# A change to a kernel

A Trainium2 kernel in raw Bass. Each change is traced through the code before it is run; then its result is given, and at the end why.

## The inputs

The reference program's inputs, by name, type and shape:

~~~text
x: float32 [12500, 16]
src: int32 [412500]
dst: int32 [412500]
edge_attr_8: float32 [412500, 8]
edge_weight: float32 [412500]
L0_gnn_W1: float32 [32, 16]
L0_gnn_b1: float32 [32]
L0_gnn_W2: float32 [16, 32]
L0_gnn_b2: float32 [16]
L1_gnn_node_enc_w0: float32 [16, 64]
L1_gnn_node_enc_b0: float32 [64]
L1_gnn_node_enc_w1: float32 [64, 64]
L1_gnn_node_enc_b1: float32 [64]
L1_gnn_node_enc_g: float32 [64]
L1_gnn_node_enc_beta: float32 [64]
L1_gnn_edge_enc_w0: float32 [8, 64]
L1_gnn_edge_enc_b0: float32 [64]
L1_gnn_edge_enc_w1: float32 [64, 64]
L1_gnn_edge_enc_b1: float32 [64]
L1_gnn_edge_enc_g: float32 [64]
L1_gnn_edge_enc_beta: float32 [64]
L1_gnn_edge_blk_w0: float32 [2, 192, 64]
L1_gnn_edge_blk_b0: float32 [2, 64]
L1_gnn_edge_blk_w1: float32 [2, 64, 64]
L1_gnn_edge_blk_b1: float32 [2, 64]
L1_gnn_edge_blk_g: float32 [2, 64]
L1_gnn_edge_blk_beta: float32 [2, 64]
L1_gnn_node_blk_w0: float32 [2, 128, 64]
L1_gnn_node_blk_b0: float32 [2, 64]
L1_gnn_node_blk_w1: float32 [2, 64, 64]
L1_gnn_node_blk_b1: float32 [2, 64]
L1_gnn_node_blk_g: float32 [2, 64]
L1_gnn_node_blk_beta: float32 [2, 64]
L1_gnn_dec_w0: float32 [64, 64]
L1_gnn_dec_b0: float32 [64]
L1_gnn_dec_w1: float32 [64, 16]
L1_gnn_dec_b1: float32 [16]
~~~

## The kernel

This version passes the check below. Parts that the changes do not touch are left out, as marked.

~~~python
import concourse.bass as bass
from concourse import mybir
from contextlib import ExitStack
F32, I32, BF16 = mybir.dt.float32, mybir.dt.int32, mybir.dt.bfloat16
ACT = mybir.ActivationFunctionType
ALU = mybir.AluOpType
AX = mybir.AxisListType
N = 12500
E = 412500
C = 98
NP = 128 * C
G = 8
NIT = 404
# ... lines 14 to 19 stand in the diff
TILE_SLOT = [SLOT_TILE.index(t) for t in range(G)]
ENGINES = ("tensor", "vector", "scalar", "gpsimd", "sync")
def in_block(nc, progs):
    with nc.Block() as block:
        for e, go in progs.items():
            {"tensor": block.tensor, "vector": block.vector, "scalar": block.scalar,
             "gpsimd": block.gpsimd, "sync": block.sync}[e](go)
class Flow:
    def __init__(self, nc, kept):
        self.nc, self.kept = nc, kept
        self.q = {e: [] for e in ENGINES}
    def count(self, name, by):
        sem, n = self.kept[name] if name in self.kept else (self.kept["ctx"].enter_context(self.nc.semaphore(f"f_{name}")), 0)
        self.kept[name] = (sem, n + by)
        return self.kept[name]
    def op(self, e, fn, *toks):
        tok = self.count(e, 1)
        self.q[e].append((toks, fn, tok[0], 1))
        return tok
    def dma(self, e, name, fn, *toks):
        tok = self.count("d_" + name, 16)
        self.q[e].append((toks, fn, tok[0], 16))
        return tok
    def wait(self, e, *toks):
        self.q[e].append((toks, None, None, 0))
    def emit(self, e, eng):
        seen = {}
        for toks, fn, sem, inc in self.q[e]:
# ... lines 48 to 53 left out
    def run(self, warm):
        def prog(e):
            def go(eng):
                if e == "scalar":
                    warm(eng)
                self.emit(e, eng)
            return go
        in_block(self.nc, {e: prog(e) for e in ENGINES if self.q[e]})
def bc(ap, shape):
    return ap.to_broadcast(shape)
def build(nc, a, out):
    ctx = ExitStack()
    with ctx:
        def sbuf(c, name, shape, dt=F32):
            return c.enter_context(nc.sbuf_tensor(name, shape, dt))
        def dram(name, shape, dt=F32):
            return nc.dram_tensor(name, shape, dt, kind="Internal").ap()
# ... lines 71 to 77 stand in the diff
        same_d = dram("same_d", (NT,))
        chain_d = dram("chain_d", (NT,))
        xs_d = dram("xs_d", (NP, 16))
        ys_d = dram("ys_d", (NP, 16))
# ... lines 82 to 84 left out
        z_d = dram("z_d", (NIT, 128, 512))
        r_d = dram("r_d", (NIT, 128, 512))
        ps = [ctx.enter_context(nc.psum_tensor(f"ps{i}", [128, 512], F32)) for i in range(6)]
        psw = ctx.enter_context(nc.psum_tensor("psw", [128, 1024], F32))
        ident = sbuf(ctx, "ident", [128, 128])
        iow = sbuf(ctx, "iow", [128, 128])
# ... lines 91 to 93 left out
        dlT = sbuf(ctx, "dlT", [128, NT])
        gidx = sbuf(ctx, "gidx", [128, C], I32)
        lidx = sbuf(ctx, "lidx", [128, NB], I32)
        basei = sbuf(ctx, "basei", [1, NT], I32)
        xf = sbuf(ctx, "xf", [128, C, 16])
        dis = sbuf(ctx, "dis", [128, C])
        cnt = sbuf(ctx, "cnt", [128, C])
        e_w1 = [sbuf(ctx, f"e_w1_{i}", [128, 128]) for i in range(3)]
        e_b1 = [sbuf(ctx, f"e_b1_{i}", [3, 512], BF16) for i in range(3)]
# ... lines 103 to 115 left out
        e_g = [sbuf(ctx, f"e_g{i}", [128, 64]) for i in range(3)]
        e_be = [sbuf(ctx, f"e_be{i}", [128, 64]) for i in range(3)]
        d_w0 = sbuf(ctx, "d_w0", [64, 64])
        d_w1 = sbuf(ctx, "d_w1", [64, 16])
        d_b1 = sbuf(ctx, "d_b1", [1, 16])
        g_w1 = sbuf(ctx, "g_w1", [16, 32])
# ... lines 122 to 127 stand in the diff
            eng.tensor_scalar(t.bitcast(I32), v.bitcast(I32), 1, None, ALU.arith_shift_right)
            eng.drain()
            eng.tensor_scalar(y.bitcast(I32), t.bitcast(I32), -1.0, MAGIC, ALU.mult, ALU.add)
            for _ in range(3):
                eng.drain()
                eng.tensor_tensor(t, y, y, ALU.mult)
                eng.drain()
                eng.scalar_tensor_tensor(out=m, in0=t, scalar=-0.5, in1=v, op0=ALU.mult, op1=ALU.mult)
                eng.drain()
                last = eng.scalar_tensor_tensor(out=y, in0=m, scalar=1.5, in1=y, op0=ALU.add, op1=ALU.mult)
# ... lines 138 to 146 stand in the diff
            t0 = f.op("gpsimd", lambda e: e.memset(ident[:, :], 0.0))
            t_id = f.op("gpsimd", lambda e: e.affine_select(
                out=ident[:, :], in_=ident[:, :], compare_op=ALU.not_equal, fill=1.0, base=0,
                pattern=[[-1, 128]], channel_multiplier=1), t0)
            iowi = sbuf(c, "iowi", [128, 128], I32)
            iopi = sbuf(c, "iopi", [128, 1], I32)
            ioti = sbuf(c, "ioti", [128, NB], I32)
            ionn = sbuf(c, "ionn", [C, 128], I32)
            t1 = f.op("gpsimd", lambda e: e.iota(iowi[:, :], pattern=[[1, 128]], base=0, channel_multiplier=0))
# ... lines 156 to 194 stand in the diff
                                                            op0=ALU.mult, op1=ALU.add), t, t3)
            hii = sbuf(c, "hii", [128, NB], I32)
# ... lines 197 to 204 stand in the diff
            tt = f.op("vector", lambda e: e.tensor_copy(lof[:, :], loi[:, :]), tt)
            def per(ap, n):
# ... lines 207 to 214 left out
            cum = sbuf(c, "cum", [C, 128])
# ... lines 216 to 228 left out
            tm = f.op("gpsimd", lambda e: e.affine_select(out=tri[:, :], in_=tri[:, :], compare_op=ALU.is_gt, fill=0.0,
                                                          base=0, pattern=[[1, C]], channel_multiplier=-1), tm)
# ... lines 231 to 233 left out
            tx = f.op("vector", lambda e: e.tensor_tensor_scan(gf[:, :], one2[:, :], mx[:, :], 0.0, ALU.mult, ALU.max), t)
# ... lines 235 to 239 left out
                     if C + 1 <= 128 else None, t)
            p3 = f.op("tensor", lambda e: e.matmul(ps[3][0:C, 0:1], row2[0:1, 0:C], ones[0:1, 0:1], start=True, stop=True), t)
# ... lines 242 to 247 stand in the diff
            t = f.op("vector", lambda e: e.tensor_tensor(gi[:, :], nn[:, :], cum[:, :], ALU.add), t, t6)
            t = f.dma("sync", "gi", lambda e: e.dma_start(gi_d.rearrange("(p n) -> p n", p=C), gi[:, :]), t)
# ... lines 250 to 255 stand in the diff
                return v.rearrange("(o f) -> o f", o=1)
            w1t = [sbuf(c, f"w1t{i}", [128, 64]) for i in range(6)]
# ... lines 258 to 303 left out
            load(d_b1[:, :], rowv(a["L1_gnn_dec_b1"]))
            load(g_w1[:, :], a["w1t"])
# ... lines 306 to 312 stand in the diff
                return f.op("vector", lambda e: e.tensor_copy(dst[64:128, 64:128], src[64:128, :]), tok, z)
            def parts3(name, dst, rest, W, times, tok):
                for k in range(3):
                    part = sbuf(c, f"{name}_p{k}", [1, W * times], BF16)
# ... lines 317 to 320 left out
                    if k < 2:
                        left = sbuf(c, f"{name}_r{k}", [1, W])
                        tok = f.op("vector", lambda e, left=left, rest=rest, part=part: e.tensor_tensor(
                            left[:, :], rest[:, :], part[:, 0:W], ALU.subtract), t)
                        rest = left
            for i in range(6):
                t = f.op("vector", lambda e, i=i: e.reduce_sum(mm[i][:, :], w1t[i][:, :], axis=AX.X), tw)
                t2 = f.op("vector", lambda e, i=i: e.reduce_sum(mb[i][:, :], b1t[i][:, :], axis=AX.X), tw)
                t = f.op("vector", lambda e, i=i: e.tensor_scalar(mm[i][:, :], mm[i][:, :], 1.0 / 64, None, ALU.mult), t)
                t2 = f.op("vector", lambda e, i=i: e.tensor_scalar(mb[i][:, :], mb[i][:, :], 1.0 / 64, None, ALU.mult), t2)
                if i < 3:
                    t = f.op("vector", lambda e, i=i: e.tensor_scalar(w1t[i][:, :], w1t[i][:, :], mm[i][:, 0:1], None, ALU.subtract), t)
                    t2 = f.op("vector", lambda e, i=i: e.tensor_scalar(b1t[i][:, :], b1t[i][:, :], mb[i][:, 0:1], None, ALU.subtract), t2)
                    bdiag(e_w1[i], w1t[i], t)
                    parts3(f"e{i}", e_b1[i], b1t[i], 64, 8, t2)
                else:
                    f.op("vector", lambda e, i=i: e.tensor_scalar(n_w1[i - 3][:, :], w1t[i][0:64, :], mm[i][0:64, 0:1], None, ALU.subtract), t)
                    t2 = f.op("vector", lambda e, i=i: e.tensor_scalar(b1t[i][:, :], b1t[i][:, :], mb[i][:, 0:1], None, ALU.subtract), t2)
# ... lines 339 to 348 left out
                parts3(f"b{s}", bab[s], both, 128, 4, t)
            for i, (g, s) in enumerate([(0, 0), (0, 1), (1, 1)]):
# ... lines 351 to 358 stand in the diff
            with eng.Fori(3, NIT // 4) as i:
                for b in range(4):
                    step(i * 4 + b, i, b)
            for j in range(NIT, NIT + tail):
                step(j, j // 4, j % 4)
        def stage(j, off):
            return not isinstance(j, int) or 0 <= j - off < NIT
        def done(eng, sem, j, off):
            v = j - (off - 1)
            if not isinstance(v, int) or v > 0:
                eng.wait_ge(sem, v)
# ... lines 370 to 376 left out
        iow8 = bc(iow[:, :].rearrange("p (o e) -> p o e", o=1), [128, G, 128])
        def onehot(eng, P, j):
# ... lines 379 to 417 stand in the diff
            FS = (64 if mlp else 0) + (FG if ew2 is not None else 0)
            FM = FS - FG if ew2 is not None else 64
            SP_ = 128 if FS == 80 else FS
            seg_rows = seg_d.rearrange("w t f -> w (t f)")
            with ExitStack() as c:
                def many(name, shape, dt=F32, n=2):
                    return [sbuf(c, f"{tag}_{name}{b}", shape, dt) for b in range(n)]
                def sem(name):
                    return c.enter_context(nc.semaphore(f"{tag}_{name}"))
# ... lines 427 to 430 left out
                P = many("P", [128, G, 128])
                R = many("R", [128, G, FS])
                sg = many("sg", [128, G * FS])
                s_m = sems("mark")
                s_ix, s_g, s_so = sems("ix", 4), sems("g", 4), sems("so")
                v_p, p_seg, a_seg = sem("vp"), sem("pseg"), sem("aseg")
# ... lines 437 to 455 left out
                def sp(eng):
                    def step(j, i, b):
# ... lines 458 to 484 left out
                        if stage(j, L_ST):
# ... lines 486 to 488 left out
                            eng.dma_start(seg_rows[:, bass.ds((j - L_ST) * (G * FS), G * FS)], sg[k][:, :]).then_inc(s_so[k], 16)
# ... lines 490 to 495 left out
                    for k in range(2):
                        eng.wait_ge(s_so[k], 16 * (NIT // 2))
                        if zout is not None:
                            eng.wait_ge(s_ro[k], 16 * (NIT // 2))
                def pool(eng):
                    def step(j, i, b):
                        if stage(j, L_GA):
                            k = (b - L_GA) % 4
                            landed(eng, s_ix, 1, i, b, L_GA)
                            if expand:
                                done(eng, v_add, j, L_GA + 4)
                            if ew2 is not None:
                                done(eng, v_msg, j, L_GA + 4)
                            settle(eng, s_m[1])
                            for s in range(G):
                                eng.indirect_dma_start(out=gt[k][:, s, :], out_offset=None, in_=table[:, :],
                                                       in_offset=bass.IndirectOffsetOnAxis(ap=ix[k][:, s:s + 1], axis=0),
                                                       ).then_inc(s_g[k], 16)
                    drive(eng, step, L_GA)
                def dve(eng):
                    def step(j, i, b):
                        if stage(j, L_ADD) and expand:
# ... lines 518 to 521 left out
                            eng.tensor_tensor(Gs[k][:, :], pexp[k], gt[k4][:, :, :].rearrange("p s f -> p (s f)"),
                                              ALU.add).then_inc(v_add, 1)
                        if stage(j, L_LN):
                            k, k4 = (b - L_LN) % 2, (b - L_LN) % 4
                            done(eng, p_seg, j, L_LN + 2)
                            onehot(eng, P[k], j - L_LN).then_inc(v_p, 1)
                            if ew2 is not None:
                                landed(eng, s_g, G, i, b, L_LN)
                                eng.tensor_tensor(R[k][:, :, FM:FS], gt[k4][:, :, :],
                                                  bc(ew2[:, bass.ds((j - L_LN) * G, G)].rearrange("p (s o) -> p s o", o=1),
                                                     [128, G, FG]), ALU.mult).then_inc(v_msg, 1)
                            if mlp:
# ... lines 534 to 542 left out
                                eng.tensor_tensor(R[k][:, :, 0:64], ps[2 + k][:, :].rearrange("p (s f) -> p s f", s=G),
                                                  bc(yy[:, :].rearrange("p (s o) -> p s o", o=1), [128, G, 64]),
                                                  ALU.mult).then_inc(v_ln, 1)
                    drive(eng, step, L_LN)
                def act(eng):
                    warm(eng)
                    def step(j, i, b):
                        if stage(j, L_PT) and expand:
                            landed(eng, s_dl, 1, i, b, L_PT)
                            done(eng, a_pt, j, L_PT + 1)
                            eng.activation(ab[:, :], dl[(b - L_PT) % 2][:, :], ACT.Abs, bias=iop[:, 0:1]).then_inc(a_ab, 1)
# ... lines 554 to 571 left out
                        if stage(j, L_SEG):
# ... lines 573 to 575 left out
                            eng.activation(sg[k][:, :].rearrange("p (t f) -> p t f", t=G),
                                           psw[:, 0:G * SP_].rearrange("p (t f) -> p t f", t=G)[:, :, 0:FS],
                                           ACT.Copy).then_inc(a_seg, 1)
                            if zout is not None:
                                done(eng, p_rt, j, L_SEG)
                                landed(eng, s_ro, 1, i, b, L_SEG + 2)
                                eng.activation(rT[k][:, :], ps[5][:, :], ACT.Copy).then_inc(a_rt, 1)
                    drive(eng, step, L_SEG)
                def pe(eng):
                    def step(j, i, b):
# ... lines 586 to 594 left out
                        if stage(j, L_PRE) and mlp:
# ... lines 596 to 607 left out
                            last.then_inc(p_pre, 1)
                        if stage(j, L_SEG):
# ... lines 610 to 620 left out
                            last.then_inc(p_seg, 1)
                            if zout is not None:
# ... lines 623 to 631 left out
                                last.then_inc(p_rt, 1)
                        if stage(j, L_EXP) and expand:
# ... lines 634 to 641 left out
                            last.then_inc(p_b, 1)
                    drive(eng, step, L_SEG)
                in_block(nc, {"sync": sp, "gpsimd": pool, "vector": dve, "scalar": act, "tensor": pe})
        SUM_COLS = 20
        def node_sums(f, c, tag, seg_d, FS, agg, meanwhile=None):
# ... lines 647 to 650 left out
            K = sbuf(c, f"{tag}_K", [FS, NT])
# ... lines 652 to 682 left out
        def sums_of(tag, seg_d, FS, agg):
            with ExitStack() as c:
                f = Flow(nc, kept)
                toks = node_sums(f, c, tag, seg_d, FS, agg)
                f.wait("gpsimd", *toks[SUM_COLS - 1::SUM_COLS], toks[-1])
                f.run(warm)
        def skewed(groups):
            groups, live, end = list(groups), [], object()
            while groups or live:
                live += groups[:1]
                groups = groups[1:]
                live = [g for g in live if next(g, end) is not end]
        GROUPS = [(g, min(4, C - g)) for g in range(0, C, 4)]
        def all16(ap):
            return ap[:, :, :].rearrange("p c f -> p (c f)")
        def b16(v):
            return bc(v[:, :].rearrange("p (c o) -> p c o", o=1), [128, C, 16])
        def norm16(f, x, t1, st, tok):
            t = f.op("vector", lambda e: e.reduce_sum(st[0][:, :], x[:, :, :], axis=AX.X), tok)
            t = f.op("vector", lambda e: e.tensor_scalar(st[1][:, :], st[0][:, :], 1.0 / 16, None, ALU.mult), t)
            t = f.op("vector", lambda e: e.tensor_tensor(x[:, :, :], x[:, :, :], b16(st[1]), ALU.subtract), t)
            t = f.op("vector", lambda e: e.tensor_tensor(t1[:, :, :], x[:, :, :], x[:, :, :], ALU.mult), t)
            t = f.op("vector", lambda e: e.reduce_sum(st[0][:, :], t1[:, :, :], axis=AX.X), t)
            t = f.op("vector", lambda e: e.tensor_scalar(st[1][:, :], st[0][:, :], 1.0 / 16, EPS, ALU.mult, ALU.add), t)
            t = f.op("vector", lambda e: newton(e, st[2][:, :], st[1][:, :], st[0][:, :], st[3][:, :]), t)
            return f.op("vector", lambda e: e.tensor_tensor(x[:, :, :], x[:, :, :], b16(st[2]), ALU.mult), t)
        def some(*toks):
            return [t for t in toks if t is not None]
        def transposed(f, src, g, m, K, bank, dst, src_tok, bank_free, dst_free, by="scalar"):
            for i in range(m):
                p = f.op("tensor", lambda e, i=i: e.matmul(bank[0:K, 128 * i:128 * i + 128], src(g + i), ident[:, :],
                                                           start=True, stop=True), *some(src_tok, bank_free))
# ... lines 715 to 822 stand in the diff
                w1, b1 = n_w1[stage_i], n_b1[stage_i]
                F_ = {}
                if edges is not None:
                    agg = sbuf(c, f"{tag}_agg", [128, C, 64])
# ... lines 827 to 834 left out
                def group(n, g, m):
                    k = n % 2
                    W = 128 * m
# ... lines 838 to 919 left out
                if nxt is not None:
                    f.wait("sync", F_[("AB", 0)], F_[("AB", 1)])
                if dec:
                    st = [sbuf(c, f"{tag}_st{i}", [128, C]) for i in range(4)]
                    t1 = sbuf(c, f"{tag}_t1", [128, C, 16])
# ... lines 925 to 928 left out
                    t = f.dma("sync", "out", lambda e: e.dma_start(
                        out[full * C:N, :].rearrange("(o c) f -> o (c f)", o=1),
# ... lines 931 to 936 stand in the diff
        edge_loop("s1", 64, ta_d, seg64_d, mlp=(e_w1[2], e_b1[2]), expand=True, zsrc=(z_d, r_d), zws=(zw[1], zw[2]))
        node_phase("n1", 128, lambda i: NA[:, i, :], nb_w0[1], n_b0[2], 2, True, dec=True, edges=2)
def kernel(**inputs):
# ... lines 940 to 945 left out
    def padded(x, fill):
        return _np.concatenate([x, _np.full((pad,) + x.shape[1:], fill, x.dtype)])
    def slots(x):
        x = x.reshape(NIT, 2, 4, 128).transpose(3, 0, 2, 1)
# ... lines 950 to 956 stand in the diff
    arr["dst_s"] = slots(dst)
    arr["dst_t"] = dst.reshape(NT, 128)
    base, last = dst[0::128], dst[127::128]
    arr["base_n"], arr["last_n"] = base, last
    arr["base_s"] = base.reshape(NIT, 2, 4).transpose(0, 2, 1).reshape(NT)
# ... lines 962 to 968 stand in the diff
    arr["w1t"], arr["w2t"] = v.pop("L0_gnn_W1").T, v.pop("L0_gnn_W2").T
    arr.update(v)
# ... lines 971 to 980 left out
~~~

## The check

Each version is built for the chip and then run in the instruction-level simulator with its race detector on. The run must end, and the outputs must be finite and agree with the reference within bounds. A version can fail by a data race, a semaphore race, a deadlock, NaN or inf, wrong values, a read of memory that it has not written, or a refusal by the build. The simulator fills memory that was never written with NaN and refuses most reads of bytes that still belong to an earlier tile.

## Change 1, to the kernel above

~~~diff
--- before.py
+++ after.py
@@ -14,6 +14,7 @@
 NT = NIT * G
 NB = 26
 NTL = NT - (NB - 1) * 128
+TABW = 258
 EPS = 1e-5
 MAGIC = 1597463007.0
 SLOT_TILE = [(s // 2) + 4 * (s % 2) for s in range(G)]
@@ -71,7 +72,10 @@
         kept = {"ctx": ctx}
         dl_d = dram("dl_d", (NT * 128,), BF16)
         gi_d = dram("gi_d", (NP,), I32)
-        seg4_d = dram("seg4_d", (128, NT, 4))
+        ti_d = dram("ti_d", (NP,), I32)
+        tab_d = dram("tab_d", (NT, TABW))
+        run_d = dram("run_d", (2, NT))
+        car_d = dram("car_d", (2, NT))
         seg80_d = dram("seg80_d", (128, NT, 80))
         seg16_d = dram("seg16_d", (128, NT, 16))
         seg64_d = dram("seg64_d", (128, NT, 64))
@@ -122,6 +126,9 @@
         g_b1 = sbuf(ctx, "g_b1", [32, 1])
         g_w2 = sbuf(ctx, "g_w2", [32, 16])
         g_b2 = sbuf(ctx, "g_b2", [128, 16])
+        NA = sbuf(ctx, "NA", [128, C, 128])
+        tidx = sbuf(ctx, "tidx", [128, C], I32)
+        nodei = sbuf(ctx, "nodei", [128, C], I32)
         def warm(eng):
             eng.activation(wrm[:, 1:2], wrm[:, 0:1], ACT.Silu)
         def newton(eng, y, v, t, m):
@@ -138,9 +145,6 @@
             return last
         with ExitStack() as c:
             f = Flow(nc, kept)
-            wsem = "w"
-            def load(dst, src, *toks):
-                return f.dma("sync", wsem, lambda eng: eng.dma_start(dst, src), *toks)
             f.op("vector", lambda e: e.memset(wrm[:, :], 0.5))
             f.op("vector", lambda e: e.memset(ones[:, :], 1.0))
             f.op("vector", lambda e: e.memset(ones3[:, :], 1.0))
@@ -156,39 +160,23 @@
             t2 = f.op("gpsimd", lambda e: e.iota(iopi[:, :], pattern=[[0, 1]], base=0, channel_multiplier=-1))
             t3 = f.op("gpsimd", lambda e: e.iota(ioti[:, :], pattern=[[128, NB]], base=0, channel_multiplier=1))
             t4 = f.op("gpsimd", lambda e: e.iota(ionn[:, :], pattern=[[1, 128]], base=0, channel_multiplier=128))
+            f.op("gpsimd", lambda e: e.iota(nodei[:, :], pattern=[[1, C]], base=0, channel_multiplier=C))
             t_iow = f.op("vector", lambda e: e.tensor_copy(iow[:, :], iowi[:, :]), t1)
             f.op("vector", lambda e: e.tensor_copy(iop[:, :], iopi[:, :]), t2)
-            dsl = sbuf(c, "dsl", [128, NT], I32)
-            bsl = sbuf(c, "bsl", [128, NT], I32)
-            lsl = sbuf(c, "lsl", [128, NT], I32)
-            dnat = sbuf(c, "dnat", [101, 32, 128], I32)
-            dlb = sbuf(c, "dlb", [101, 32, 128], BF16)
             bpq = sbuf(c, "bpq", [128, NB], I32)
             lpq = sbuf(c, "lpq", [128, NB], I32)
             zrow = sbuf(c, "zrow", [128, 64])
-            ld = f.dma("sync", "i0", lambda e: e.dma_start(dsl[:, :], a["dst_s"]))
-            ld = f.dma("sync", "i0", lambda e: e.dma_start(bsl[:, :], a["base_s"].partition_broadcast(128)))
-            t = f.op("vector", lambda e: e.tensor_tensor(dlT[:, :], dsl[:, :], bsl[:, :], ALU.subtract), ld)
-            ld = f.dma("sync", "i1", lambda e: e.dma_start(dnat[:, :, :], a["dst_t"].rearrange("(p q) e -> p q e", p=101)))
-            td = f.op("vector", lambda e: e.tensor_tensor(
-                dlb[:, :, :], dnat[:, :, :], bc(dnat[:, :, 0:1], [101, 32, 128]), ALU.subtract), ld)
-            f.dma("sync", "st", lambda e: e.dma_start(dl_d.rearrange("(p n) -> p n", p=101),
-                                                      dlb[:, :, :].rearrange("p q e -> p (q e)")), td)
-            ld = f.dma("sync", "i2", lambda e: e.dma_start(bsl[:, :], a["base_n"].partition_broadcast(128)), t)
-            ld = f.dma("sync", "i2", lambda e: e.dma_start(lsl[:, :], a["last_n"].partition_broadcast(128)))
-            f.op("vector", lambda e: e.tensor_scalar(basei[:, :], bsl[0:1, :], 64.0, None, ALU.mult), ld)
-            same = sbuf(c, "same", [128, NT])
-            chain = sbuf(c, "chain", [128, NT])
-            sz = f.op("vector", lambda e: e.memset(same[:, 0:1], 0.0))
-            t = f.op("vector", lambda e: e.tensor_tensor(same[:, 1:NT], bsl[:, 1:NT], lsl[:, 0:NT - 1], ALU.is_equal), ld)
-            sg = f.op("vector", lambda e: e.tensor_tensor(dsl[:, :].bitcast(F32), bsl[:, :], lsl[:, :], ALU.is_equal), ld, t)
-            cz = f.op("vector", lambda e: e.memset(chain[:, 0:1], 0.0))
-            t5 = f.op("vector", lambda e: e.tensor_tensor(chain[:, 1:NT], same[:, 1:NT],
-                                                          dsl[:, 0:NT - 1].bitcast(F32), ALU.mult), sg, t)
-            f.dma("sync", "st", lambda e: e.dma_start(same_d.rearrange("(o n) -> o n", o=1), same[0:1, :]), t, sz)
-            f.dma("sync", "st", lambda e: e.dma_start(chain_d.rearrange("(o n) -> o n", o=1), chain[0:1, :]), t5, cz)
             ld = f.dma("sync", "i3", lambda e: e.dma_start(bpq[:, :], a["base_pq"]))
             ld = f.dma("sync", "i3", lambda e: e.dma_start(lpq[:, :], a["last_pq"]))
+            room = NA[:, :, :].rearrange("p c f -> p (c f)")
+            tab = room[0:101, 0:32 * TABW].rearrange("p (q e) -> p q e", e=TABW)
+            msk = room[0:101, 32 * TABW:32 * TABW + 4096].rearrange("p (q e) -> p q e", e=128)
+            dnat, wnat = tab[:, :, 0:128].bitcast(I32), tab[:, :, 128:256]
+            bn, ln = sbuf(c, "bn", [2, NT], I32), sbuf(c, "ln", [2, NT], I32)
+            ld_d = f.dma("sync", "i1", lambda e: e.dma_start(dnat, a["dst_t"].rearrange("(p q) e -> p q e", p=101)))
+            ld_w = f.dma("sync", "i2", lambda e: e.dma_start(wnat, a["ew_t"].rearrange("(p q) e -> p q e", p=101)))
+            f.dma("sync", "i0", lambda e: e.dma_start(bn[:, :], a["base_n"].partition_broadcast(2)))
+            ld_n = f.dma("sync", "i0", lambda e: e.dma_start(ln[:, :], a["last_n"].partition_broadcast(2)))
             lf = sbuf(c, "lf", [128, NB])
             t = f.op("vector", lambda e: e.tensor_tensor(lf[:, :], lpq[:, :], bpq[:, :], ALU.subtract), ld)
             f.op("vector", lambda e: e.scalar_tensor_tensor(out=lidx[:, :], in0=lf[:, :], scalar=float(NT), in1=ioti[:, :],
@@ -197,8 +185,8 @@
             loi = sbuf(c, "loi", [128, NB], I32)
             hif = sbuf(c, "hif", [128, NB])
             lof = sbuf(c, "lof", [128, NB])
-            ohh = sbuf(c, "ohh", [128, NB, 128])
-            ohl = sbuf(c, "ohl", [128, NB, 128])
+            ohh = sbuf(c, "ohh", [128, NB, 128], BF16)
+            ohl = sbuf(c, "ohl", [128, NB, 128], BF16)
             t = f.op("vector", lambda e: e.tensor_scalar(hii[:, :], bpq[:, :], 7, None, ALU.arith_shift_right), ld)
             tt = f.op("vector", lambda e: e.tensor_scalar(loi[:, :], bpq[:, :], 127, None, ALU.bitwise_and), ld)
             t = f.op("vector", lambda e: e.tensor_copy(hif[:, :], hii[:, :]), t)
@@ -242,6 +230,10 @@
             t = f.op("vector", lambda e: e.tensor_copy(col[:, 0:1], ps[1][0:C, 0:1]), p1)
             t5 = f.op("vector", lambda e: e.tensor_copy(col[:, 1:2], ps[3][0:C, 0:1]), p3)
             t6 = f.op("vector", lambda e: e.tensor_scalar(cum[:, :], cum[:, :], col[:, 0:1], -1.0, ALU.add, ALU.add), t, p1)
+            ti = sbuf(c, "ti", [C, 128], I32)
+            t = f.op("vector", lambda e: e.tensor_copy(ti[:, :], cum[:, :]), t6)
+            t = f.dma("sync", "ti", lambda e: e.dma_start(ti_d.rearrange("(p n) -> p n", p=C), ti[:, :]), t)
+            f.dma("sync", "st", lambda e: e.dma_start(tidx[:, :], ti_d.rearrange("(p n) -> p n", p=128)), t)
             t7 = f.op("vector", lambda e: e.tensor_scalar(mx[:, :], gf[:, :], col[:, 1:2], None, ALU.max), t5, p2)
             t = f.op("vector", lambda e: e.tensor_tensor(gf[:, :], nn[:, :], mx[:, :], ALU.subtract), t7)
             t = f.op("vector", lambda e: e.tensor_scalar(nn[:, :], gf[:, :], 127.0, float(NT), ALU.min, ALU.mult), t)
@@ -250,6 +242,94 @@
             f.dma("sync", "st", lambda e: e.dma_start(gidx[:, :], gi_d.rearrange("(p n) -> p n", p=128)), t)
             t = f.op("vector", lambda e: e.memset(zrow[:, :], 0.0))
             f.dma("sync", "st", lambda e: e.dma_start(tb_d[NP:NP + 128, :], zrow[:, :]), t)
+            lastd = bc(dnat[:, :, 127:128], [101, 32, 128])
+            cn, es = sbuf(c, "cn", [101, 32]), sbuf(c, "es", [101, 32])
+            crs = sbuf(c, "crs", [101, 2, 32])
+            same, chain, runs = [sbuf(c, n, [2, NT]) for n in ("same", "chain", "runs")]
+            t = f.op("vector", lambda e: e.tensor_tensor(msk, dnat, lastd, ALU.is_equal), ld_d)
+            t1 = f.op("vector", lambda e: e.reduce_sum(cn[:, :], msk, axis=AX.X), t)
+            f.dma("sync", "rn", lambda e: e.dma_start(run_d[1, :].rearrange("(p q) -> p q", p=101), cn[:, :]), t1)
+            t = f.op("vector", lambda e: e.tensor_tensor(msk, msk, wnat, ALU.mult), t1, ld_w)
+            t = f.op("vector", lambda e: e.reduce_sum(es[:, :], msk, axis=AX.X), t)
+            tr = f.dma("sync", "rn", lambda e: e.dma_start(run_d[0, :].rearrange("(p q) -> p q", p=101), es[:, :]), t)
+            tr = f.dma("sync", "rl", lambda e: e.dma_start(runs[:, :], run_d), tr)
+            tb = f.op("vector", lambda e: e.tensor_scalar(basei[:, :], bn[0:1, :], 64.0, None, ALU.mult), ld_n)
+            sz = f.op("vector", lambda e: e.memset(same[:, 0:1], 0.0))
+            t = f.op("vector", lambda e: e.tensor_tensor(same[:, 1:NT], bn[:, 1:NT], ln[:, 0:NT - 1], ALU.is_equal), ld_n)
+            one = ln[:, :].bitcast(F32)
+            sg = f.op("vector", lambda e: e.tensor_tensor(one, bn[:, :], ln[:, :], ALU.is_equal), t, tb)
+            cz = f.op("vector", lambda e: e.memset(chain[:, 0:1], 0.0))
+            t5 = f.op("vector", lambda e: e.tensor_tensor(chain[:, 1:NT], same[:, 1:NT], one[:, 0:NT - 1], ALU.mult), sg)
+            f.dma("sync", "st", lambda e: e.dma_start(same_d.rearrange("(o n) -> o n", o=1), same[0:1, :]), t, sz)
+            f.dma("sync", "st", lambda e: e.dma_start(chain_d.rearrange("(o n) -> o n", o=1), chain[0:1, :]), t5, cz)
+            into = bn[:, :].bitcast(F32)
+            z = f.op("vector", lambda e: e.memset(into[:, 0:1], 0.0), sg)
+            t = f.op("vector", lambda e: e.tensor_tensor(into[:, 1:NT], runs[:, 0:NT - 1], same[:, 1:NT], ALU.mult), tr, t, sg)
+            t = f.op("vector", lambda e: e.tensor_tensor_scan(runs[:, :], chain[:, :], into, 0.0, ALU.mult, ALU.add), t, z, t5, cz)
+            t = f.dma("sync", "cr", lambda e: e.dma_start(car_d, runs[:, :]), t)
+            t = f.dma("sync", "cl", lambda e: e.dma_start(crs[:, :, :], car_d.rearrange("f (p q) -> p f q", p=101)), t)
+            t = f.op("vector", lambda e: e.tensor_copy(tab[:, :, 256:258], crs[:, :, :].rearrange("p f q -> p q f")), t)
+            f.dma("sync", "st", lambda e: e.dma_start(tab_d.rearrange("(p q) e -> p q e", p=101), tab), t)
+            f.wait("sync", kept["d_st"])
+            f.run(lambda eng: None)
+        cg = ctx.enter_context(ExitStack())
+        ew = sbuf(cg, "ew", [128, NT])
+        ys = sbuf(cg, "ys", [128, C, 16])
+        with ExitStack() as c:
+            f = Flow(nc, kept)
+            queues = ["sync", "scalar"]
+            def load(dst, src, *toks):
+                queues.reverse()
+                return f.dma(queues[0], "w", lambda eng: eng.dma_start(dst, src), *toks)
+            dsl = sbuf(c, "dsl", [128, NT], I32)
+            bsl = sbuf(c, "bsl", [128, NT], I32)
+            dlb = room[0:101, 32 * TABW:32 * TABW + 2048].bitcast(BF16).rearrange("p (q e) -> p q e", e=128)
+            DC = 7
+            gd = [sbuf(c, f"gd{b}", [128, DC, TABW]) for b in range(3)]
+            hit = [sbuf(c, f"hit{b}", [128, DC, 128]) for b in range(2)]
+            dsum = sbuf(c, "dsum", [128, C])
+            add2 = [sbuf(c, f"add2{b}", [128, DC, 2]) for b in range(2)]
+            dg, nt1, nt2, y = [sbuf(c, f"dg{i}", [128, C]) for i in range(4)]
+            xs = ys
+            def degrees():
+                used = [None] * 3
+                for n, lo in enumerate(range(0, C, DC)):
+                    m, k = min(DC, C - lo), n % 3
+                    for q in range(m):
+                        t = f.dma("gpsimd", f"g{k}", lambda e, k=k, q=q, lo=lo: e.indirect_dma_start(
+                            out=gd[k][:, q, :], out_offset=None, in_=tab_d,
+                            in_offset=bass.IndirectOffsetOnAxis(ap=tidx[:, lo + q:lo + q + 1], axis=0)), *([used[k]] if used[k] else []))
+                    dst, wt = gd[k][:, 0:m, 0:128].bitcast(I32), gd[k][:, 0:m, 128:256]
+                    h, ad = hit[n % 2][:, 0:m, :], add2[n % 2][:, 0:m, :]
+                    node = nodei[:, lo:lo + m].rearrange("p (c o) -> p c o", o=1)
+                    t1 = f.op("vector", lambda e, h=h, dst=dst, node=node, m=m: e.tensor_tensor(
+                        h, dst, bc(node, [128, m, 128]), ALU.is_equal), t)
+                    t2 = f.op("vector", lambda e, h=h, lo=lo, m=m: e.reduce_sum(cnt[:, lo:lo + m], h, axis=AX.X), t1)
+                    t3 = f.op("vector", lambda e, h=h, ad=ad, k=k, m=m: e.tensor_tensor(
+                        ad, gd[k][:, 0:m, 256:258], bc(h[:, :, 0:1], [128, m, 2]), ALU.mult), t1)
+                    t4 = f.op("vector", lambda e, h=h, wt=wt: e.tensor_tensor(h, h, wt, ALU.mult), t2, t3)
+                    used[k] = t4
+                    t5 = f.op("vector", lambda e, h=h, lo=lo, m=m: e.reduce_sum(dsum[:, lo:lo + m], h, axis=AX.X), t4)
+                    cv, dv = [v[:, lo:lo + m].rearrange("p (c o) -> p c o", o=1) for v in (cnt, dsum)]
+                    f.op("vector", lambda e, cv=cv, ad=ad: e.tensor_tensor(cv, cv, ad[:, :, 1:2], ALU.add), t3)
+                    t = f.op("vector", lambda e, dv=dv, ad=ad: e.tensor_tensor(dv, dv, ad[:, :, 0:1], ALU.add), t5)
+                return t
+            t_deg = degrees()
+            tw = f.dma("sync", "xl", lambda e: e.dma_start(xf[:, :, :], a["x"].rearrange("(p c) f -> p c f", p=128)))
+            t = f.op("vector", lambda e: e.tensor_scalar(dg[:, :], dsum[:, :], 1.0, None, ALU.add), t_deg)
+            tp = f.op("vector", lambda e: e.tensor_scalar(dis[:, :], dg[:, :], 0.0, None, ALU.is_gt), t)
+            t = f.op("vector", lambda e: e.tensor_scalar(dg[:, :], dg[:, :], 1e-30, None, ALU.max), t, tp)
+            t = f.op("vector", lambda e: newton(e, y[:, :], dg[:, :], nt1[:, :], nt2[:, :]), t)
+            t = f.op("vector", lambda e: e.tensor_tensor(dis[:, :], dis[:, :], y[:, :], ALU.mult), t, tp)
+            t_xs = f.op("vector", lambda e: e.tensor_tensor(
+                xs[:, :, :], xf[:, :, :], bc(dis[:, :].rearrange("p (c o) -> p c o", o=1), [128, C, 16]), ALU.mult), t, tw)
+            ld = f.dma("sync", "i0", lambda e: e.dma_start(dsl[:, :], a["dst_s"]))
+            ld = f.dma("sync", "i0", lambda e: e.dma_start(bsl[:, :], a["base_s"].partition_broadcast(128)))
+            f.dma("sync", "st", lambda e: e.dma_start(ew[:, :], a["ew_s"]))
+            f.op("vector", lambda e: e.tensor_tensor(dlT[:, :], dsl[:, :], bsl[:, :], ALU.subtract), ld)
+            td = f.op("vector", lambda e: e.tensor_tensor(dlb, dnat, bc(dnat[:, :, 0:1], [101, 32, 128]), ALU.subtract))
+            f.dma("sync", "st", lambda e: e.dma_start(dl_d.rearrange("(p n) -> p n", p=101),
+                                                      dlb.rearrange("p q e -> p (q e)")), td)
             def colv(v):
                 return v.rearrange("(p o) -> p o", o=1)
             def rowv(v):
@@ -306,7 +386,7 @@
             load(g_b1[:, :], colv(a["L0_gnn_b1"]))
             load(g_w2[:, :], a["w2t"])
             load(g_b2[:, :], a["L0_gnn_b2"].partition_broadcast(128))
-            tw = load(xf[:, :, :], a["x"].rearrange("(p c) f -> p c f", p=128))
+            tw = kept["d_w"]
             def bdiag(dst, src, tok):
                 z = f.op("vector", lambda e: e.memset(dst[:, :], 0.0))
                 f.op("vector", lambda e: e.tensor_copy(dst[0:64, 0:64], src[0:64, :]), tok, z)
@@ -351,8 +431,10 @@
                 zt = sbuf(c, f"zt{i}", [128, 64])
                 t = f.op("vector", lambda e, g=g, s=s, zt=zt: e.tensor_scalar(zt[:, :], w0t[s][:, :], gct[g][:, 0:1], None, ALU.mult), tw)
                 bdiag(zw[i], zt, t)
+            f.dma("sync", "st", lambda e: e.dma_start(xs_d.rearrange("(p c) f -> p (c f)", p=128),
+                                                      xs[:, :, :].rearrange("p c f -> p (c f)")), t_xs)
             f.wait("sync", kept["d_st"], kept["d_w"])
-            f.run(lambda eng: None)
+            f.run(warm)
         def drive(eng, step, tail):
             for j in range(12):
                 step(j, j // 4, j % 4)
@@ -379,39 +461,6 @@
             return eng.tensor_tensor(P[:, :, :], iow8,
                                      bc(dlT[:, bass.ds(j * G, G)].rearrange("p (s o) -> p s o", o=1), [128, G, 128]),
                                      ALU.is_equal)
-        def degree_loop(ew4, segd, dlh, iowh):
-            iow8h = bc(iowh[:, :].rearrange("p (o e) -> p o e", o=1), [128, G, 128])
-            with ExitStack() as c:
-                P = [sbuf(c, f"dP{b}", [128, G, 128], BF16) for b in range(4)]
-                v_p, p_s, a_e, d_s = [c.enter_context(nc.semaphore(f"dg_{n}")) for n in ("p", "s", "e", "d")]
-                def dve(eng):
-                    def step(j, i, b):
-                        done(eng, p_s, j, 4)
-                        eng.tensor_tensor(P[b][:, :, :], iow8h,
-                                          bc(dlh[:, bass.ds(j * G, G)].rearrange("p (s o) -> p s o", o=1), [128, G, 128]),
-                                          ALU.is_equal).then_inc(v_p, 1)
-                    drive(eng, step, 0)
-                def pe(eng):
-                    def step(j, i, b):
-                        done(eng, v_p, j, 0)
-                        done(eng, a_e, j, 4)
-                        for s in range(G):
-                            t = SLOT_TILE[s]
-                            last = eng.matmul(ps[b][:, 4 * t:4 * t + 4], P[b][:, s, :],
-                                              ew4[:, bass.ds(j * G + s, 1), :].rearrange("p o f -> p (o f)"), start=True, stop=True)
-                        last.then_inc(p_s, 1)
-                    drive(eng, step, 0)
-                def act(eng):
-                    warm(eng)
-                    def step(j, i, b):
-                        done(eng, p_s, j, 0)
-                        eng.activation(segd[:, bass.ds(j * G, G), :].rearrange("p t f -> p (t f)"), ps[b][:, 0:4 * G],
-                                       ACT.Copy).then_inc(a_e, 1)
-                    drive(eng, step, 0)
-                    eng.wait_ge(a_e, NIT)
-                    eng.dma_start(seg4_d.rearrange("w t f -> w (t f)"), segd[:, :, :].rearrange("p t f -> p (t f)")).then_inc(d_s, 16)
-                    eng.wait_ge(d_s, 16)
-                in_block(nc, {"vector": dve, "tensor": pe, "scalar": act})
         L_IX, L_DL, L_BW, L_PT, L_EXP, L_ADD, L_Z, L_PRE, L_LN, L_SEG, L_ST = 0, 1, 2, 2, 3, 4, 4, 5, 6, 7, 8
         def edge_loop(tag, FG, table, seg_d, mlp=None, attr=False, expand=False, zsrc=(), zws=(), zout=None, ew2=None):
             L_GA = 2 if expand else 3
@@ -715,108 +764,70 @@
             if by == "scalar":
                 return f.op("scalar", lambda e: e.activation(dst[0:K, 0:128 * m], bank[0:K, 0:128 * m], ACT.Copy), p, *some(dst_free))
             return f.op("vector", lambda e: e.tensor_copy(dst[0:K, 0:128 * m], bank[0:K, 0:128 * m]), p, *some(dst_free))
-        NA = sbuf(ctx, "NA", [128, C, 128])
-        with ExitStack() as cg:
-            ew = sbuf(cg, "ew", [128, NT])
-            ys = sbuf(cg, "ys", [128, C, 16])
-            with ExitStack() as c:
-                ew4 = NA[:, :, :].rearrange("p c f -> p (c f)")[:, 0:2 * NT].bitcast(BF16).rearrange("p (t f) -> p t f", f=4)
-                segd = sbuf(c, "segd", [128, NT, 4])
-                dlh, iowh = sbuf(c, "dlh", [128, NT], BF16), sbuf(c, "iowh", [128, 128], BF16)
-                f = Flow(nc, kept)
-                def part(k):
-                    return ew4[:, :, k:k + 1].rearrange("p t o -> p (t o)")
-                f.op("vector", lambda e: e.tensor_copy(dlh[:, :], dlT[:, :]))
-                f.op("vector", lambda e: e.tensor_copy(iowh[:, :], iow[:, :]))
-                left = segd[:, :, 0:1].rearrange("p t o -> p (t o)")
-                t = f.dma("sync", "ew", lambda e: e.dma_start(ew[:, :], a["ew_s"]))
-                f.op("gpsimd", lambda e: e.memset(part(3), 1.0))
-                t1 = f.op("vector", lambda e: e.tensor_copy(part(0), ew[:, :]), t)
-                t = f.op("vector", lambda e: e.tensor_tensor(left, ew[:, :], part(0), ALU.subtract), t1)
-                t1 = f.op("vector", lambda e: e.tensor_copy(part(1), left), t)
-                f.op("vector", lambda e: e.tensor_tensor(part(2), left, part(1), ALU.subtract), t1)
-                f.run(warm)
-                degree_loop(ew4, segd, dlh, iowh)
-            with ExitStack() as c:
-                agg = sbuf(c, "agg4", [128, C, 4])
-                sums_of("ns4", seg4_d, 4, agg)
-                dg, t1, t2, y = [sbuf(c, f"dg{i}", [128, C]) for i in range(4)]
-                xs = sbuf(c, "xs0", [128, C, 16])
-                f = Flow(nc, kept)
-                f.op("vector", lambda e: e.tensor_copy(cnt[:, :].rearrange("p (c o) -> p c o", o=1), agg[:, :, 3:4]))
-                t = f.op("vector", lambda e: e.reduce_sum(dg[:, :], agg[:, :, 0:3], axis=AX.X))
-                t = f.op("vector", lambda e: e.tensor_scalar(dg[:, :], dg[:, :], 1.0, None, ALU.add), t)
-                tp = f.op("vector", lambda e: e.tensor_scalar(dis[:, :], dg[:, :], 0.0, None, ALU.is_gt), t)
-                t = f.op("vector", lambda e: e.tensor_scalar(dg[:, :], dg[:, :], 1e-30, None, ALU.max), t, tp)
-                t = f.op("vector", lambda e: newton(e, y[:, :], dg[:, :], t1[:, :], t2[:, :]), t)
-                t = f.op("vector", lambda e: e.tensor_tensor(dis[:, :], dis[:, :], y[:, :], ALU.mult), t, tp)
-                t = f.op("vector", lambda e: e.tensor_tensor(xs[:, :, :], xf[:, :, :], b16(dis), ALU.mult), t)
-                t = f.dma("sync", "o", lambda e: e.dma_start(xs_d.rearrange("(p c) f -> p (c f)", p=128), all16(xs)), t)
-                f.wait("sync", t)
-                f.run(warm)
-            edge_loop("g1", 16, xs_d, seg80_d, mlp=(e_w1[0], e_b1[0]), attr=True, zout=z_d, ew2=ew)
-            with ExitStack() as c:
-                agg = sbuf(c, "agg80", [128, C, 80])
-                sums_of("ns80", seg80_d, 80, agg)
-                tx = sbuf(c, "tx", [128, C, 16])
-                xT = [sbuf(c, f"c1x{i}", [16, 512]) for i in range(2)]
-                hT = [sbuf(c, f"c1h{i}", [32, 512]) for i in range(2)]
-                tmp = sbuf(c, "c1t", [128, C, 64])
-                f = Flow(nc, kept)
-                gb = bc(e_g[0][:, :].rearrange("p (o f) -> p o f", o=1), [128, C, 64])
-                bb = bc(e_be[0][:, :].rearrange("p (o f) -> p o f", o=1), [128, C, 64])
-                cb = bc(cnt[:, :].rearrange("p (c o) -> p c o", o=1), [128, C, 64])
-                t = f.op("vector", lambda e: e.tensor_tensor(tx[:, :, :], xf[:, :, :], b16(dis), ALU.mult))
-                t = f.op("vector", lambda e: e.tensor_tensor(tx[:, :, :], tx[:, :, :], agg[:, :, 64:80], ALU.add), t)
-                t = f.op("vector", lambda e: e.tensor_tensor(tx[:, :, :], tx[:, :, :], b16(dis), ALU.mult), t)
-                bf, xfree, hfree, hb, yb = [None] * 2, [None] * 2, [None] * 2, [None] * 2, [None] * 2
-                def group(n, g, m):
-                    k = n % 2
-                    ex = transposed(f, lambda i: tx[:, i, :], g, m, 16, ps[k], xT[k], t, bf[k], xfree[k], by="vector")
-                    bf[k] = ex
-                    yield
-                    p = f.op("tensor", lambda e: e.matmul(ps[2 + k][0:32, 0:128 * m], g_w1[:, :], xT[k][:, 0:128 * m],
-                                                          start=True, stop=True), ex, *some(hb[k]))
-                    xfree[k] = p
-                    h = f.op("scalar", lambda e: e.activation(hT[k][:, 0:128 * m], ps[2 + k][0:32, 0:128 * m], ACT.Relu,
-                                                              bias=g_b1[:, 0:1]), p, *some(hfree[k]))
-                    hb[k] = h
-                    yield
-                    for i in range(m):
-                        p = f.op("tensor", lambda e, i=i: e.matmul(ps[4 + k][:, 16 * i:16 * i + 16], hT[k][:, 128 * i:128 * i + 128],
-                                                                   g_w2[:, :], start=True, stop=True), h, *some(yb[k]))
-                    hfree[k] = p
-                    yb[k] = f.op("vector", lambda e: e.tensor_tensor(
-                        ys[:, g:g + m, :], ps[4 + k][:, 0:16 * m].rearrange("p (c f) -> p c f", f=16),
-                        bc(dis[:, g:g + m].rearrange("p (c o) -> p c o", o=1), [128, m, 16]), ALU.mult), p)
-                skewed(group(n, g, m) for n, (g, m) in enumerate(GROUPS))
-                t = f.dma("sync", "o", lambda e: e.dma_start(ys_d.rearrange("(p c) f -> p (c f)", p=128), all16(ys)), yb[0], yb[1])
-                f.wait("sync", t)
-                t1 = f.op("gpsimd", lambda e: e.tensor_tensor(NA[:, :, 64:128], agg[:, :, 0:64], gb, ALU.mult))
-                t2 = f.op("gpsimd", lambda e: e.tensor_tensor(tmp[:, :, :], cb, bb, ALU.mult))
-                f.op("gpsimd", lambda e: e.tensor_tensor(NA[:, :, 64:128], NA[:, :, 64:128], tmp[:, :, :], ALU.add), t1, t2)
-                f.run(warm)
-            edge_loop("g2", 16, ys_d, seg16_d, ew2=ew)
-            with ExitStack() as c:
-                agg = sbuf(c, "agg16", [128, C, 16])
-                sums_of("ns16", seg16_d, 16, agg)
-                f = Flow(nc, kept)
-                st = [sbuf(c, f"c2s{i}", [128, C]) for i in range(4)]
-                t1 = sbuf(c, "c2t", [128, C, 16])
-                b2 = bc(g_b2[:, :].rearrange("p (o f) -> p o f", o=1), [128, C, 16])
-                t = f.op("vector", lambda e: e.tensor_tensor(agg[:, :, :], agg[:, :, :], ys[:, :, :], ALU.add))
-                t = f.op("vector", lambda e: e.tensor_tensor(agg[:, :, :], agg[:, :, :], b16(dis), ALU.mult), t)
-                t = f.op("vector", lambda e: e.tensor_tensor(agg[:, :, :], agg[:, :, :], b2, ALU.add), t)
-                t = f.op("vector", lambda e: e.tensor_tensor(xf[:, :, :], xf[:, :, :], agg[:, :, :], ALU.add), t)
-                norm16(f, xf, t1, st, t)
-                f.run(warm)
+        edge_loop("g1", 16, xs_d, seg80_d, mlp=(e_w1[0], e_b1[0]), attr=True, zout=z_d, ew2=ew)
+        with ExitStack() as c:
+            agg = sbuf(c, "agg80", [128, C, 80])
+            sums_of("ns80", seg80_d, 80, agg)
+            tx = sbuf(c, "tx", [128, C, 16])
+            xT = [sbuf(c, f"c1x{i}", [16, 512]) for i in range(2)]
+            hT = [sbuf(c, f"c1h{i}", [32, 512]) for i in range(2)]
+            tmp = sbuf(c, "c1t", [128, C, 64])
+            f = Flow(nc, kept)
+            gb = bc(e_g[0][:, :].rearrange("p (o f) -> p o f", o=1), [128, C, 64])
+            bb = bc(e_be[0][:, :].rearrange("p (o f) -> p o f", o=1), [128, C, 64])
+            cb = bc(cnt[:, :].rearrange("p (c o) -> p c o", o=1), [128, C, 64])
+            t = f.op("vector", lambda e: e.tensor_tensor(tx[:, :, :], xf[:, :, :], b16(dis), ALU.mult))
+            t = f.op("vector", lambda e: e.tensor_tensor(tx[:, :, :], tx[:, :, :], agg[:, :, 64:80], ALU.add), t)
+            t = f.op("vector", lambda e: e.tensor_tensor(tx[:, :, :], tx[:, :, :], b16(dis), ALU.mult), t)
+            bf, xfree, hfree, hb, yb = [None] * 2, [None] * 2, [None] * 2, [None] * 2, [None] * 2
+            def group(n, g, m):
+                k = n % 2
+                ex = transposed(f, lambda i: tx[:, i, :], g, m, 16, ps[k], xT[k], t, bf[k], xfree[k], by="vector")
+                bf[k] = ex
+                yield
+                p = f.op("tensor", lambda e: e.matmul(ps[2 + k][0:32, 0:128 * m], g_w1[:, :], xT[k][:, 0:128 * m],
+                                                      start=True, stop=True), ex, *some(hb[k]))
+                xfree[k] = p
+                h = f.op("scalar", lambda e: e.activation(hT[k][:, 0:128 * m], ps[2 + k][0:32, 0:128 * m], ACT.Relu,
+                                                          bias=g_b1[:, 0:1]), p, *some(hfree[k]))
+                hb[k] = h
+                yield
+                for i in range(m):
+                    p = f.op("tensor", lambda e, i=i: e.matmul(ps[4 + k][:, 16 * i:16 * i + 16], hT[k][:, 128 * i:128 * i + 128],
+                                                               g_w2[:, :], start=True, stop=True), h, *some(yb[k]))
+                hfree[k] = p
+                yb[k] = f.op("vector", lambda e: e.tensor_tensor(
+                    ys[:, g:g + m, :], ps[4 + k][:, 0:16 * m].rearrange("p (c f) -> p c f", f=16),
+                    bc(dis[:, g:g + m].rearrange("p (c o) -> p c o", o=1), [128, m, 16]), ALU.mult), p)
+            skewed(group(n, g, m) for n, (g, m) in enumerate(GROUPS))
+            t = f.dma("sync", "o", lambda e: e.dma_start(ys_d.rearrange("(p c) f -> p (c f)", p=128), all16(ys)), yb[0], yb[1])
+            f.wait("sync", t)
+            t1 = f.op("gpsimd", lambda e: e.tensor_tensor(NA[:, :, 64:128], agg[:, :, 0:64], gb, ALU.mult))
+            t2 = f.op("gpsimd", lambda e: e.tensor_tensor(tmp[:, :, :], cb, bb, ALU.mult))
+            f.op("gpsimd", lambda e: e.tensor_tensor(NA[:, :, 64:128], NA[:, :, 64:128], tmp[:, :, :], ALU.add), t1, t2)
+            f.run(warm)
+        edge_loop("g2", 16, ys_d, seg16_d, ew2=ew)
+        with ExitStack() as c:
+            agg = sbuf(c, "agg16", [128, C, 16])
+            sums_of("ns16", seg16_d, 16, agg)
+            f = Flow(nc, kept)
+            st = [sbuf(c, f"c2s{i}", [128, C]) for i in range(4)]
+            t1 = sbuf(c, "c2t", [128, C, 16])
+            b2 = bc(g_b2[:, :].rearrange("p (o f) -> p o f", o=1), [128, C, 16])
+            t = f.op("vector", lambda e: e.tensor_tensor(agg[:, :, :], agg[:, :, :], ys[:, :, :], ALU.add))
+            t = f.op("vector", lambda e: e.tensor_tensor(agg[:, :, :], agg[:, :, :], b16(dis), ALU.mult), t)
+            t = f.op("vector", lambda e: e.tensor_tensor(agg[:, :, :], agg[:, :, :], b2, ALU.add), t)
+            t = f.op("vector", lambda e: e.tensor_tensor(xf[:, :, :], xf[:, :, :], agg[:, :, :], ALU.add), t)
+            norm16(f, xf, t1, st, t)
+            f.run(warm)
         def node_phase(tag, K, src, w0, b0, stage_i, add, nxt=None, dec=False, edges=None):
             with ExitStack() as c:
                 f = Flow(nc, kept)
                 def two(name, shape):
                     return [sbuf(c, f"{tag}_{name}{b}", shape) for b in range(2)]
                 xT, hT, sq, rr = two("xT", [K, 512]), two("hT", [64, 512]), two("sq", [128, 4, 64]), two("rr", [128, 4, 64])
-                nT, AB = two("nT", [64, 512]), two("AB", [128, 4, 128])
+                nT = two("nT", [64, 512])
+                AB = two("AB", [128, 4, 128]) if nxt is not None else None
                 d2 = two("d2", [64, 512]) if dec else None
                 sc = [two(n, [128, 4]) for n in ("ss", "vv", "yy", "tt", "mm")]
                 fin = sbuf(c, f"{tag}_fin", [128, C, 16]) if dec else None
@@ -931,6 +942,7 @@
                         fin[full:full + 1, 0:N - full * C, :].rearrange("p c f -> p (c f)")), t)
                     f.wait("sync", t)
                 f.run(warm)
+        cg.close()
         node_phase("ne", 16, lambda i: xf[:, i, :], n_w0, n_b0[0], 0, False, nxt=0)
         edge_loop("s0", 64, ta_d, seg64_d, mlp=(e_w1[1], e_b1[1]), expand=True, zsrc=(z_d,), zws=(zw[0],), zout=r_d)
         node_phase("n0", 128, lambda i: NA[:, i, :], nb_w0[0], n_b0[1], 1, True, nxt=1, edges=1)
@@ -950,7 +962,7 @@
         return _np.ascontiguousarray(x.reshape(128, NT))
     src = padded(v.pop("src"), 0)
     dst = padded(v.pop("dst"), N)
-    ew = slots(padded(v.pop("edge_weight"), 0))
+    ew = padded(v.pop("edge_weight"), 0)
     attr = padded(v.pop("edge_attr_8"), 0).reshape(NIT, 2, 4 * 128, 8).transpose(0, 1, 3, 2)
     arr = {}
     arr["src_s"] = slots(src).reshape(128, NIT, G).transpose(1, 0, 2)
@@ -962,7 +974,7 @@
     for n, x in (("base_pq", base), ("last_pq", last)):
         x = _np.concatenate([x, _np.full(NB * 128 - NT, 16000, x.dtype)])
         arr[n] = x.reshape(NB, 128).T
-    arr["ew_s"] = ew
+    arr["ew_s"], arr["ew_t"] = slots(ew), ew.reshape(NT, 128)
     arr["attr_t"] = attr.reshape(NIT, 16, 512)
     x = v.pop("x")
     arr["x"] = _np.concatenate([x, _np.zeros((NP - N, 16), x.dtype)])
~~~

### Trace

**Step 1. Hunks in order.**
- Constant TABW = 258.
- DRAM: seg4_d goes; ti_d, tab_d (3232, 258), run_d and car_d (2, 3232) arrive.
- Persistent SBUF: NA moves up; tidx and nodei are new.
- First Flow: the old `load`, dsl/bsl/lsl/dnat/dlb and the [128, NT] same/chain go. nodei iota, the NA views tab and msk, and [2, NT] bn, ln, same, chain, runs arrive.
- ohh and ohl become BF16.
- ti is stored and reloaded as tidx.
- The run and carry table is built, then the Flow runs.
- Second Flow: ew and ys in cg, loads alternating over two queues, degrees() by gather, xs aliased on ys, then dlT, dlb and the weights.
- tw becomes kept["d_w"], the xs_d store moves here, and warm is used.
- degree_loop, its wrapper and the ns4 sums are removed; the rest is dedented; AB becomes conditional; cg.close() is added; the host adds ew_t.

**Step 2. Views in NA.** NA holds 98*128 = 12544 fp32 per partition. tab takes 32*258 = 8256 and msk takes 4096 more, ending at 12352. dlb later takes 8256 to 10304, which is 4096 bf16. tab and msk are disjoint. dlb overlays only msk, which is dead after the first block, so dnat survives for `td`. All three fit.

**Step 3. Index of the tile.** `t6` gives cum = cum + col - 1, apparently the last tile whose base is at most the node. ti is stored as node = row*128 + col and reloaded as p*98 + c, and nodei has channel_multiplier C = 98, so the two agree. The top value is 3231 for node 12500 and above, because the 1196 pad edges have dst 12500; that is inside 3232 rows. Could it be -1? Only for nodes below dst[0]. With 33 edges per node on average, node 0 has edges in any ordinary input. The input generator is not printed, so this stays a small risk.

**Step 4. Degree arithmetic.** For node v with T the last tile of base <= v, edges outside T exist only if base[T] == v. carry[T] = chain[T]*carry[T-1] + runs[T-1]*same[T], where chain[T] = same[T]*(base[T-1]==last[T-1]). If T-1 is wholly v, the carry is 128 plus the previous carry. If it only ends in v, it is the trailing run. At T=0 both are memset to zero. The gathered row adds the carry only where `h[:, :, 0:1]` is 1, which is base[T]==v. run_d row 0 is weights and row 1 counts; `p f q -> p q f` puts weight in column 256 and count in 257. dsum takes ad 0:1 and cnt takes 1:2, which match. A node with no edges gets zero from both. Values compared stay below 2^24, so VectorE's fp32 comparison is exact.

**Step 5. Aliases in the first Flow.** Does `one` overwrite ln too early? same's op reads ln, and sg waits on t and tb. Does `into` overwrite bn early? Its readers are basei, same and sg; the memset waits on sg, sg waited on t and tb, and the `into` product also waits on sg. The scan writes runs, which the `into` product read; it waits on that token, and on z, t5 and cz. Its inputs are chain and into, so out overlaps no input. msk is rewritten after t1, with ld_w waited.

**Step 6. DMAs of the first Flow.** "rn" holds two stores and `tr` waits for the total, 32. The Trainium skill's DMA page warns that two in-flight DMAs on one semaphore let a partial count pass; here the full total is awaited. i0 is likewise awaited at 32, and in the second Flow at 64 after the first pair had finished. The tab_d store waits on the copy of crs; vector had already waited on ld_d and ld_w before that copy, so all 258 columns are written. `f.wait("sync", kept["d_st"])` covers tidx, gidx, tab_d, same_d and chain_d. nodei's own token has no waiter in its block. Its reader is in the next Block, past the block's end, whose internals are not printed; the old gpsimd memset of part(3) crossed a block boundary in the same form, with PE reading it.

**Step 7. Gathers.** 98/7 gives 14 full chunks. n=0: 7 gathers on g0, wait 112. n=3: every gather waits on used[0] = t4 of n=0. t4 waits on t2 and t3, and the counts are of one in-order queue, so t1 and the carry read in t3 are past, and t4 itself reads the weights last. Thus all reads of gd[0] precede its refill, and g0 goes to 224 only after 112 was met. n=13 uses g1 after n=10 in the same way. Each gather is [128, 258] with one offset column, the same operand form as edge_loop's.

**Step 8. hit and add2, two deep.** Does t1 of n=2 overwrite hit[0] while t5 of n=0 reads it? The dv add of n=0 waits on t5 on the vector queue itself, so every later vector instruction is behind t5. add2[0] is read by cv and dv of n=0; t2 of n=1 waits on t1 of n=1, a higher count on the same vector semaphore, which strict FIFO ScalarE/VectorE queues reach after those two. t3 of n=2 comes later. cv also reads cnt, written by t2, and waits on t3, a higher count.

**Step 9. Two queues on semaphore d_w.** Sync and scalar both raise it, so an intermediate count would be ambiguous. The printed consumers in this Flow start from tw = kept["d_w"], taken after the last load, so the wait is met only when every load has landed. Loads in lines 258 to 303 are left out; whether one of them is awaited singly cannot be read. Both engines are legal HWDGE issuers. The scalar program begins with warm, which reads wrm written in the first block.

**Step 10. Progress.** Sync stops at td, a vector op after the degree work. Ahead of td, vector stops at gathers, xl and i0; xl and i0 are issued before td's store. GpSimd stops on t4 only. The weight ops come after td in vector order, so no cycle forms. The xs_d store waits on t_xs, already behind.

**Step 11. xs aliases ys.** xs is written in t_xs and stored to xs_d, counted in d_st before the final wait. ys is next written after g1. g1 gathers from xs_d, not SBUF, so nothing stale is used.

**Step 12. Operands and removed code.** The BF16 one-hots hold 0 and 1 exactly; their matmul lines are left out, but both sides change together. newton's scratch is nt1 and nt2, separate from dg and y. No later printed reader names seg4_d, agg4 or degree_loop. AB is None only when nxt is None, which is n1; the printed use, `F_[("AB", 0)]`, is under `nxt is not None`, and its other uses are left out. cg closes after g2, and later phases do not name ew or ys.

**Step 13. Space.** The second Flow holds dsl+bsl 25856, gd 21672, hit 7168, about 2 KiB of small tiles, ew+ys 19200 and NA 50176: roughly 126 KB beside weights. The old first Flow's large tiles held about 116 KB without NA beside the same weights. The total cannot be formed from printed lines, which leaves some risk; known persistents (dlT, basei, xf) add about 32 KB.

**Step 14. Weighing.** No fault was reached. The riskiest new access is the refill of gd[k] by gathers, closed by `used[k] = t4` with t4 waiting on t2 and t3. Remaining doubts are space, left-out load tokens and a first destination above zero. The forecast is a pass.

Verdict before the run: it passes the check (chance of passing: 82 in 100).

### Result

The version passed the check.

## Why change 1 passed

A near version failed with a semaphore race:

~~~text
SemaphoreRace: DVE (I-458) waits for semaphore $117 f_d_w >= 16, which can be met by Activation (I-645) (incremented it to 16) and also by Activation (I-669) (incremented it to 400): on hardware the wait may pass after either.
~~~

From that version to this one:

~~~diff
--- before.py
+++ after.py
@@ -316,5 +316,5 @@
                 return t
             t_deg = degrees()
-            tw = load(xf[:, :, :], a["x"].rearrange("(p c) f -> p c f", p=128))
+            tw = f.dma("sync", "xl", lambda e: e.dma_start(xf[:, :, :], a["x"].rearrange("(p c) f -> p c f", p=128)))
             t = f.op("vector", lambda e: e.tensor_scalar(dg[:, :], dsum[:, :], 1.0, None, ALU.add), t_deg)
             tp = f.op("vector", lambda e: e.tensor_scalar(dis[:, :], dg[:, :], 0.0, None, ALU.is_gt), t)
~~~

The easiest place to break is the semaphore behind `load`. That helper now does `queues.reverse()` and raises `d_w` from both sync and scalar, so an intermediate count does not identify one load while the others are not ordered after it or after the wait. The full total covers them all.

`t_xs` needs x before the weight loads have been waited for. The line that keeps this right is `tw = f.dma("sync", "xl", ...)`: x has its own semaphore, no other printed transfer raises it, and `t_xs` waits for its 16. The later printed uses of the weights in the second Flow start from `tw = kept["d_w"]`, taken after the last load, so they wait for the total.

The near version had `tw = load(xf[:, :, :], ...)`. It was the first load, and after the reversal it went to scalar. The message shows DVE waiting for `f_d_w >= 16`, which I-645 could meet (to 16) and I-669 also (to 400). DVE (I-458) is likely `t_xs` and I-645 likely the x load.

The rule behind the message: an increment that a wait does not count, but by which it can also be met, must be ordered after the wait or after the increments that it counts. The Trainium skill's DMA page adds that two transfers in flight on one semaphore can fill a count before the first has landed, so xf could be read stale on the chip (not run).

The trace in hindsight. The forecast was right. Step 9 decided it: an intermediate `d_w` count is ambiguous and the printed weight users in that Flow wait for the total. Step 10 mentions xl, but no step says that x left `d_w` because `t_xs` waits early, the point the near version isolates. Step 14 ranked the `gd[k]` refill as riskiest instead; its closure holds.

The pass settles for this check the doubts on space, on left-out load tokens and on a first destination above zero for the tested input. Steps 9, 12 and 13 leaned on left-out lines, and step 6 on unprinted Block internals.

To carry over. When a load helper starts to alternate between two DMA queues on one semaphore, check that each wait on it is for the total of all its loads, or that the loads it does not count are ordered after the wait or after those it counts; otherwise a transfer needed earlier needs its own semaphore.
